# A change to a kernel

A Trainium2 kernel in raw Bass. Each change is traced through the code before it is run; then its result is given, and at the end why.

## The inputs

From the reference program:

~~~python
kernel_name = 'mk_flamingo_gated_d2_seqx_r4_af06a6'
~~~

The reference program's inputs, by name, type and shape:

~~~text
x: float32 [2, 1024, 256]
ctx_2048: float32 [2, 77, 512]
mask_BxS2_if0: int32 [2, 77]
g_xattn: float32 [2]
g_ffn: float32 [2]
L0_xattn_W_in: float32 [256, 256]
L0_xattn_b_in: float32 [256]
L0_xattn_g_res: float32 [256]
L0_xattn_g_init: float32 [512]
L0_ffn_Wr: float32 [256, 8]
L0_ffn_br: float32 [8]
L0_ffn_W1: float32 [8, 256, 1024]
L0_ffn_b1: float32 [8, 1024]
L0_ffn_W2: float32 [8, 1024, 256]
L0_ffn_b2: float32 [8, 256]
L1_xattn_w_qkv: float32 [768, 256]
L1_xattn_w_proj: float32 [256, 256]
L1_xattn_b_proj: float32 [256]
L1_ffn_gate_w: float32 [32, 256]
L1_ffn_w1: float32 [32, 256, 192]
L1_ffn_w3: float32 [32, 256, 192]
L1_ffn_w2: float32 [32, 192, 256]
L1_ffn_e_bias: float32 [32]
~~~

## The kernel

This version passes the check below. Parts that the changes do not touch are left out, as marked.

~~~python
from contextlib import ExitStack, contextmanager
import numpy as np
import concourse.bass as bass
from concourse import mybir
F32 = mybir.dt.float32
BF16 = mybir.dt.bfloat16
F16 = mybir.dt.float16
U32 = mybir.dt.uint32
I32 = mybir.dt.int32
ALU = mybir.AluOpType
ACT = mybir.ActivationFunctionType
AX = mybir.AxisListType
P = 128
B, S, D = 2, 1024, 256
DK = D // P
NTOK = B * S
NTILE = NTOK // P
TPB = S // P
CL, CD = 77, 512
# ... lines 20 to 29 left out
NGRP = B * HEADS // GH
# ... lines 31 to 34 left out
XCH = 4
CNTB, DEPB = 4, 3
QROWS = len(QB) * HD
AROWS = QROWS + 3
LN_EPS = 1e-5
RMS_EPS = 1e-5
# ... lines 41 to 80 left out
def moments(ch, nc, stats, n, mean, var, ve, tmp, eps):
    v = nc.vector
    v.tensor_tensor(tmp[0], stats[:, :, 1], stats[:, :, 4], ALU.add)
    v.tensor_tensor(tmp[1], stats[:, :, 1], stats[:, :, 4], ALU.subtract)
    ch(v.tensor_tensor(tmp[2], stats[:, :, 2], stats[:, :, 5], ALU.add))
    v.tensor_scalar(mean, tmp[0], 0.5, None, ALU.mult)
    ch(v.tensor_tensor(tmp[3], tmp[1], tmp[1], ALU.mult))
    ch(v.tensor_scalar(tmp[2], tmp[2], 1.0 / n, None, ALU.mult))
    ch(v.scalar_tensor_tensor(var, tmp[3], 0.25, tmp[2], ALU.mult, ALU.add))
    ch(v.tensor_scalar(ve, var, eps, None, ALU.add))
def make_env(nc, ctx, a, out):
    e = Memory()
    e.nc, e.a, e.out = nc, a, out
    def sb(name, shape, dt=F32):
        return ctx.enter_context(nc.sbuf_tensor(name, shape, dt))
# ... lines 96 to 100 left out
    e.w0_in, e.w13_early, e.w13_in, e.w2_in = (ctx.enter_context(nc.semaphore(n)) for n in ("w0_in", "w13_early", "w13_in", "w2_in"))
# ... lines 102 to 110 left out
    e.stats = sb("stats", [P, NTILE, 6])
    e.mean = sb("mean", [P, NTILE])
    e.rstd = sb("rstd", [P, NTILE])
    e.shift = sb("shift", [P, NTILE])
    e.var = sb("var", [P, NTILE])
    e.ve = sb("ve", [P, NTILE])
    e.std = sb("std", [P, NTILE])
    e.tmp = sb("ln_tmp", [P, 4, NTILE])
# ... lines 119 to 131 left out
    e.ps = ctx.enter_context(nc.psum_tensor("ps", [P, 8, HB], F32))
# ... lines 133 to 135 left out
    e.y = [dram("y0", [NTOK * K0 + P, D]), dram("y1", [NT1 * P, D])]
    e.qp = dram("q_parts", [3, D, NTOK], BF16)
    e.kp = dram("k_parts", [3, D, B, KEYS], BF16)
    def carve(off, shape, dt=F32, base=e.arena):
        n = int(np.prod(shape))
        words = n * (2 if dt in (BF16, F16) else 4) // 4
        v = base[:].rearrange("p a b -> p (a b)") if len(base.shape) == 3 else base[:]
        v = v[:, off // 4: off // 4 + words]
        if dt != F32:
            v = v.bitcast(dt)
        if len(shape) == 2:
            v = v.rearrange("p (a b) -> p a b", b=shape[1])
        if len(shape) == 3:
            v = v.rearrange("p (a b c) -> p a b c", b=shape[1], c=shape[2])
        if len(shape) == 4:
            v = v.rearrange("p (a b c d) -> p a b c d", b=shape[1], c=shape[2], d=shape[3])
        return v
    e.carve = carve
    e.w1 = carve(W1_0, [2, DK, H0])
    e.w2 = carve(W2_0, [E0, HK0, D])
    e.w13 = carve(0, [E1, DK, 2 * I1])
    e.w2b = carve(W2_1, [E1, 2, D])
    e.raw = Memory()
    e.raw.wqkv = carve(RAW0, [6, D])
    e.raw.wproj = carve(RAW0 + 6 * D * 4, [DK, D])
    e.raw.gate = carve(RAW0 + (6 + DK) * D * 4, [D])
    e.raw.b1 = carve(RAW0 + (7 + DK) * D * 4, [P])
    o = e.b2_at = ARENA0_END
    e.b2bc = carve(o, [E0, D]); o += E0 * D * 4
    e.wqkv_at = o
    e.wqkvT = carve(o, [DK, 3 * D]); o += DK * 3 * D * 4
    e.ctx = carve(o, [B, CD])[0:CL]; o += B * CD * 4
    e.b1T = carve(o, [E0 * HK0]); o += E0 * HK0 * 4
    e.wr = carve(o, [DK, E0]); o += DK * E0 * 4
    e.br = carve(o, [E0]); o += E0 * 4
    e.free0 = o
    e.dep = carve(o, [B, D]); o += B * D * 4
    e.plug = carve(o, [NTOK], BF16); o += NTOK * 2
    e.winT = carve(o, [DK, D]); o += DK * D * 4
    e.free1 = o
    o = TOP
    e.wprojT = carve(o, [DK, D]); o += DK * D * 4
    e.bproj = carve(o, [D]); o += D * 4
    e.gateT = carve(o, [DK, E1])
    return e
def prepare(e):
    nc, a, ps = e.nc, e.a, e.ps
    sem = e.sem
    ctx_in, win_in, gates_in = sem("ctx_in"), sem("win_in"), sem("gates_in")
    e.small_in = sem("small_in")
    x_in = [sem(f"x_in{c}") for c in range(XCH)]
    patch_consts, ident_set, decay_set = sem("patch_consts"), sem("ident_set"), sem("decay_set")
    tr_raw, tr_done = sem("prep_tr_raw"), sem("prep_tr_done")
    pool_step, dve_step = sem("prep_pool_step"), sem("prep_dve_step")
    var_ready, std_ready = sem("prep_var"), sem("prep_std")
    u_ready, lens_ready, bidx_raw = sem("u_ready"), sem("lens_ready"), sem("bidx_raw")
    begun_ready = sem("begun_ready")
    room = [[e.arena, e.free1, TOP], [e.scr, 0, NTILE * D * 4], [e.small, 0, P * 4]]
    def buf(shape, dt=F32):
        size = int(np.prod(shape)) * (2 if dt == BF16 else 4)
        for part in room:
            if part[1] + size <= part[2]:
                part[1] += size
                return e.carve(part[1] - size, shape, dt, base=part[0])
        raise ValueError("no room for " + str(shape))
    u = buf([B, D])[0:CL]
    win = buf([DK, D])
    ginit = buf([D])[0:CL]; gres = buf([DK]); g4 = buf([4])
    tri = buf([CL])[0:CL]
    earlier = buf([CL])[0:CL]
    ones = buf([CL])[0:CL]
    tdec = buf([CL])[0:CL]
    lens_i = buf([B]).bitcast(I32)[0:CL]; lens = buf([B])[0:CL]; lens_bc = buf([B, CL])[0:CL]
    BC = B * CL
    bidx = buf([BC + B])[0:CL]
    copies = buf([B])[0:CL]; inside = buf([B])[0:CL]; counts = buf([B])[0:CL]
    counts_bc = buf([B, CL], BF16)[0:CL]
    cs = buf([B, 6])[0:CL]; cm = buf([8, B])[0:CL]
    begun = e.ysb[:].rearrange("p a b -> p (a b)").bitcast(BF16).rearrange("p (b t) -> p b t", b=B)[0:CL]
    iota_t = e.xg[:].rearrange("p a b -> p (a b)")[0:CL, 0:S]
# ... lines 216 to 222 stand in the diff
            turn.append((win[:, et, dk * P:(dk + 1) * P], P, e.winT[:, dk, et * P:(et + 1) * P], gres[:, dk:dk + 1]))
    dt = float(-np.log(-np.expm1(np.float32(-PATCH_EPS)).astype(np.float32)).astype(np.float32))
    bcoef = float(np.exp(np.float32(-PATCH_EPS)))
    decay = [bcoef * float(np.exp(-dt * k)) for k in range(CL)]
    decay = [w for w in decay if np.float32(w) > 0]
    with nc.Block() as block:
        @block.sync
# ... lines 230 to 244 stand in the diff
                (e.bin[0:CL, :], a["L0_xattn_b_in"].partition_broadcast(CL)),
            ):
                load(dst, src, win_in)
        @block.gpsimd
        def _(pool):
            ch = Chain(pool, pool_step)
            g = nc.gpsimd
            g.memset(ones, 1.0)
            g.memset(tri, 1.0)
            ch(g.memset(earlier, 1.0))
            g.affine_select(out=tri, in_=tri, compare_op=ALU.is_ge, fill=0.0, base=0, pattern=[[1, CL]], channel_multiplier=-1)
            g.affine_select(out=earlier, in_=earlier, compare_op=ALU.is_gt, fill=0.0, base=0, pattern=[[-1, CL]], channel_multiplier=1)
            g.iota(iota_t, pattern=[[1, S]], base=0, channel_multiplier=0, allow_small_or_imprecise_dtypes=True)
            g.drain().then_inc(patch_consts, 1)
            g.memset(e.ident[:], 0.0)
            ch(g.memset(tdec, 0.0))
            g.affine_select(out=e.ident[:], in_=e.ident[:], compare_op=ALU.not_equal, fill=1.0, base=0, pattern=[[-1, P]], channel_multiplier=1).then_inc(ident_set, 1)
            for k, w in enumerate(decay):
                ch(g.affine_select(out=tdec, in_=tdec, compare_op=ALU.not_equal, fill=w, base=-k, pattern=[[1, CL]], channel_multiplier=-1))
            pool.sem_inc(decay_set, 1)
            g.memset(e.identb[:], 0.0)
            g.memset(e.not_earlier[:], 0.0)
            g.memset(e.token_u[:], 0)
            ch(g.memset(e.onesb[:], 1.0))
            g.affine_select(out=e.identb[:], in_=e.identb[:], compare_op=ALU.not_equal, fill=1.0, base=0, pattern=[[-1, P]], channel_multiplier=1)
            g.affine_select(out=e.not_earlier[:], in_=e.not_earlier[:], compare_op=ALU.is_gt, fill=-1.0, base=0, pattern=[[1, P]], channel_multiplier=-1)
            g.iota(e.iota[:], pattern=[[1, P]], base=0, channel_multiplier=0, allow_small_or_imprecise_dtypes=True)
            g.iota(e.iota_p[:], pattern=[[0, 1]], base=0, channel_multiplier=1, allow_small_or_imprecise_dtypes=True)
        @block.tensor
        def _(pe):
            def turns(first, end):
                for n in range(first, end):
                    src, rows = turn[n][0:2]
                    if n >= NTR:
                        pe.wait_ge(tr_done, n - NTR + 1)
                    nc.tensor.transpose(ps[:, TRB + n % NTR, 0:rows], src, e.ident[0:rows, 0:rows]).then_inc(tr_raw, 1)
            pe.wait_ge(lens_ready, B)
# ... lines 282 to 290 stand in the diff
            for b in range(B):
# ... lines 292 to 297 stand in the diff
                for n in range(first, end):
                    rows, dst, scale = turn[n][1:]
                    act.wait_ge(tr_raw, n + 1)
                    if scale is None:
                        nc.scalar.activation(dst, ps[:, TRB + n % NTR, 0:rows], ACT.Copy).then_inc(tr_done, 1)
                    else:
# ... lines 304 to 335 stand in the diff
            ch(v.tensor_reduce(copies, same, AX.X, ALU.add))
            ch(v.scalar_tensor_tensor(counts, copies, 0.0, inside, ALU.is_equal, ALU.mult))
# ... lines 338 to 367 stand in the diff
        (e.wr, a["L0_ffn_Wr"].rearrange("(k p) e -> p k e", p=P)),
        (e.br, a["L0_ffn_br"].partition_broadcast(P)),
        (raw.wqkv, a["L1_xattn_w_qkv"].rearrange("(k p) d -> p k d", p=P)),
        (raw.wproj, a["L1_xattn_w_proj"].rearrange("(k p) d -> p k d", p=P)),
        (raw.gate[0:E1, :], a["L1_ffn_gate_w"]),
        (raw.b1[0:E0 * HK0, :], a["L0_ffn_b1"].rearrange("e (k p) -> (e k) p", p=P)),
        (e.ebias[:], a["L1_ffn_e_bias"].partition_broadcast(P)),
        (e.bproj, a["L1_xattn_b_proj"].partition_broadcast(P)),
    ):
        eng.dma_start(dst, src, allow_slow_non_contiguous=True).then_inc(e.small_in, 16)
N_SMALL = 8
W2_EARLY = 5
def load_w2_first(e, eng, ex):
    eng.dma_start(e.w2[:, ex], e.a["L0_ffn_W2"][ex].rearrange("(k p) d -> p k d", p=P)).then_inc(e.w0_in, 16)
def load_b2(e, eng):
    eng.dma_start(e.b2bc, e.a["L0_ffn_b2"].rearrange("e d -> (e d)").partition_broadcast(P).rearrange("p (e d) -> p e d", d=D)).then_inc(e.w0_in, 16)
def later_turns(e):
    turn, raw = [], e.raw
    for dk in range(DK):
        for et in range(6):
            turn.append((raw.wqkv[:, et, dk * P:(dk + 1) * P], P, e.wqkvT[:, dk, et * P:(et + 1) * P]))
        for et in range(DK):
            turn.append((raw.wproj[:, et, dk * P:(dk + 1) * P], P, e.wprojT[:, dk, et * P:(et + 1) * P]))
        turn.append((raw.gate[0:E1, dk * P:(dk + 1) * P], E1, e.gateT[:, dk, :]))
    turn.append((raw.b1[0:E0 * HK0, :], E0 * HK0, e.b1T))
    return turn
def depool_mixer(e):
    nc, ps, sem = e.nc, e.ps, e.sem
    xn_ready, xT_raw, xT_ready = sem("mix_xn_ready"), sem("mix_xT_raw"), sem("mix_xT_ready")
    mixed_raw, x_new = sem("mix_raw"), sem("mix_x_new")
    oh_ready, step, dep_taken = sem("mix_oh_ready"), sem("mix_step"), sem("mix_dep_taken")
    U = 4
    LAG = 3
    xn = e.carve(0, [U, D], base=e.scr)
    xT = e.carve(U * D * 4, [U, DK, P], base=e.scr)
    oh = e.carve(2 * U * D * 4, [U, P], base=e.scr)
    with nc.Block() as block:
        @block.sync
        def _(sp):
            load_small(e, sp)
            for ex in range(W2_EARLY):
                load_w2_first(e, sp, ex)
        @block.vector
        def _(dve):
            v = nc.vector
            ch = Chain(dve, step)
            v.tensor_tensor(e.dep[0:CL], ps[0:CL, DEPB, :].rearrange("p (b d) -> p b d", b=B), e.bin[0:CL].unsqueeze(1).broadcast_to([CL, B, D]), ALU.add).then_inc(dep_taken, 1)
            for b in range(B):
                ch(v.tensor_scalar(e.plug[0:CL, b * S:(b + 1) * S], ps[0:CL, CNTB + 2 * b:CNTB + 2 * b + 2, :].rearrange("p a b -> p (a b)"), -1.0, 0.0, ALU.add, ALU.max))
            def patch(i):
                v.tensor_scalar(oh[0:CL, i % U, :], e.plug[0:CL, i * P:(i + 1) * P], e.iota_p[0:CL, :], None, ALU.is_equal).then_inc(oh_ready, 1)
            for i in range(U):
                patch(i)
            for i in range(NTILE + 1):
                if i < NTILE:
                    dve.wait_ge(mixed_raw, i + 1)
                    v.scalar_tensor_tensor(e.x[:, i, :], ps[:, U + i % U, 0:D], e.tg[:, 0:1], e.x[:, i, :], ALU.mult, ALU.add).then_inc(x_new, 1)
                if i + U < NTILE:
                    patch(i + U)
                if i >= 1:
                    dve.wait_ge(x_new, i)
                    v.bn_stats(e.stats[:, i - 1, :], e.x[:, i - 1, :])
        @block.tensor
        def _(pe):
            for i in range(NTILE + LAG):
                if i < NTILE:
                    pe.wait_ge(xn_ready, i + 1)
                    if i == DEPB:
                        pe.wait_ge(dep_taken, 1)
                    if i >= U:
                        pe.wait_ge(xT_ready, i - U + 1)
                    for k in range(DK):
                        last = nc.tensor.transpose(ps[:, i % U, k * P:(k + 1) * P], xn[:, i % U, k * P:(k + 1) * P], e.ident[:])
                    last.then_inc(xT_raw, 1)
                if i >= LAG:
                    j = i - LAG
                    pe.wait_ge(xT_ready, j + 1)
                    pe.wait_ge(oh_ready, j + 1)
                    if j >= U:
                        pe.wait_ge(x_new, j - U + 1)
# ... lines 448 to 451 left out
        def _(act):
            for i in range(NTILE + 2):
                if i < NTILE:
                    if i >= U:
                        act.wait_ge(xT_raw, i - U + 1)
                    nc.scalar.activation(xn[:, i % U, :], e.x[:, i, :], ACT.Identity, scale=e.rstd[:, i:i + 1], bias=e.shift[:, i:i + 1]).then_inc(xn_ready, 1)
# ... lines 458 to 463 left out
def router(e, layer):
    nc, ps, sem = e.nc, e.ps, e.sem
# ... lines 466 to 470 left out
    var_ready, std_ready, rstd_ready = (sem(nm + n) for n in ("var", "std", "rstd"))
# ... lines 472 to 476 left out
    with nc.Block() as block:
        @block.vector
        def _(dve):
            v = nc.vector
            ch = Chain(dve, step)
            moments(ch, nc, e.stats, D, e.mean[:], e.var[:], e.ve[:], [e.tmp[:, n, :] for n in range(4)], LN_EPS)
            v.engine_nop().then_inc(var_ready, 1)
            dve.wait_ge(std_ready, 1)
            ch(v.reciprocal(e.rstd[:], e.std[:]))
            v.scalar_tensor_tensor(e.shift[:], e.mean[:], -1.0, e.rstd[:], ALU.mult, ALU.mult).then_inc(rstd_ready, 1)
            if layer == 0:
                dve.wait_ge(e.small_in, 16 * N_SMALL)
            for i in range(NTILE):
                dve.wait_ge(lg_raw, i + 1)
                if layer == 0:
                    v.tensor_tensor(e.logits[:, i, :], ps[:, U + i % U, 0:ne], e.br, ALU.add).then_inc(lg_done, 1)
# ... lines 493 to 495 left out
        def _(act):
            def norm(i):
# ... lines 498 to 500 left out
                nc.scalar.activation(xn[:, i % R, :], e.x[:, i, :], ACT.Identity, scale=e.rstd[:, i:i + 1], bias=e.shift[:, i:i + 1]).then_inc(xn_ready, 1)
            act.wait_ge(var_ready, 1)
            nc.scalar.activation(e.std[:], e.ve[:], ACT.Sqrt).then_inc(std_ready, 1)
# ... lines 504 to 539 left out
def route(e, layer):
    nc, ps, sem = e.nc, e.ps, e.sem
# ... lines 542 to 548 left out
    TRB, NTR = 4, 3
# ... lines 550 to 571 left out
    tiles_i = buf([ne]).bitcast(I32); tiles = buf([ne]); upto = buf([ne]); start = buf([ne]); below = buf([ne])
# ... lines 573 to 591 left out
    with nc.Block() as block:
# ... lines 593 to 610 left out
        def _(act):
            for n, (src, rows, dst) in enumerate(turn):
                act.wait_ge(tr_raw, n + 1)
                nc.scalar.activation(dst, ps[:, TRB + n % NTR, 0:rows], ACT.Copy).then_inc(tr_done, 1)
# ... lines 615 to 636 left out
        def _(dve):
            v = nc.vector
            ch = Chain(dve, step)
            if layer == 1:
                v.engine_nop().then_inc(act_in, 1)
                dve.wait_ge(act_out, 1)
                ch(v.tensor_scalar(sig, sig, 1.0, None, ALU.add))
                ch(v.reciprocal(sig, sig))
                ch(v.tensor_tensor(sel, sig, e.ebias[:].unsqueeze(1).broadcast_to([P, NTILE, ne]), ALU.add))
# ... lines 646 to 651 left out
            if layer == 0:
                ch(v.tensor_tensor(w, top[:, :, 0:kk], bc(top[:, :, 0], kk), ALU.subtract))
                v.engine_nop().then_inc(act_in, 1)
# ... lines 655 to 658 left out
            for k in range(1, kk - 1):
                ch(v.tensor_tensor(maskb, maskb if k > 1 else chosen[:, 0], chosen[:, k], ALU.add))
            v.tensor_tensor(maskb, maskb if kk > 2 else chosen[:, 0], chosen[:, kk - 1], ALU.add).then_inc(mask_ready, 1)
            if layer == 0:
                dve.wait_ge(act_out, 1)
                ch(v.tensor_reduce(tot, w, AX.X, ALU.add))
                ch(v.reciprocal(tot, tot))
                ch(v.scalar_tensor_tensor(e.gate[:, :, 0:kk], w, e.tg[:, 2:3], bc(tot, kk), ALU.mult, ALU.mult))
# ... lines 667 to 670 left out
            ch(v.tensor_tensor_scan(flat(upto_i), flat(carry), flat(place), 0.0, ALU.mult, ALU.add))
            ch(v.tensor_scalar(tiles_i, upto_i[:, :, NTILE - 1], float(P - 1), None, ALU.add))
            ch(v.tensor_scalar(tiles_i, tiles_i, 7, None, ALU.logical_shift_right))
            v.memset(below, 1.0)
            ch(v.tensor_copy(tiles, tiles_i))
            ch(v.tensor_tensor_scan(upto, below, tiles, 0.0, ALU.mult, ALU.add))
            ch(v.tensor_tensor(start, upto, tiles, ALU.subtract))
            ch(v.tensor_tensor(place, ps[:, 0, 0:N].rearrange("p (i e) -> p i e", e=ne), upto_i.rearrange("p e i -> p i e"), ALU.add))
            ch(v.scalar_tensor_tensor(place, start.unsqueeze(1).broadcast_to([P, NTILE, ne]), float(P), place, ALU.mult, ALU.add))
            for k in range(kk):
                ch(v.tensor_tensor(work, chosen[:, k], place, ALU.mult))
                ch(v.tensor_reduce(slot[:, :, k], work, AX.X, ALU.add))
# ... lines 683 to 687 left out
            ch(v.tensor_scalar(minus_part, part_i, -1.0, None, ALU.mult))
            v.engine_nop().then_inc(parts_ready, 1)
# ... lines 690 to 693 left out
            for t in range(TURNS):
# ... lines 695 to 698 left out
                for u in range(WA[t % 2], W):
                    v.tensor_scalar(row_is[t % 2][:, u, :], e.iota[:], pf[:, q + u:q + u + 1], rf[:, q + u:q + u + 1], ALU.is_equal, ALU.mult).then_inc(col_ready, 1)
            ch(v.tensor_scalar(below, upto, e.iota_p[:], None, ALU.is_le))
            ch(v.tensor_reduce(first, below, AX.X, ALU.add))
# ... lines 703 to 705 left out
            if layer == 0:
                v.tensor_scalar(none, row, 0.0, spare, ALU.is_equal, ALU.mult)
            ch(v.tensor_scalar(row_i, row, -1.0, None, ALU.add))
            if layer == 0:
                v.scalar_tensor_tensor(e.row_u[:], none, -1.0, row, ALU.add, ALU.add)
# ... lines 711 to 714 left out
        def _(pe):
            for n, (src, rows, dst) in enumerate(turn):
                if n >= NTR:
                    pe.wait_ge(tr_done, n - NTR + 1)
                nc.tensor.transpose(ps[:, TRB + n % NTR, 0:rows], src, e.ident[0:rows, 0:rows]).then_inc(tr_raw, 1)
# ... lines 720 to 774 left out
def experts0(e):
    nc, ps, sem = e.nc, e.ps, e.sem
# ... lines 777 to 791 left out
    with nc.Block() as block:
# ... lines 793 to 856 left out
        def _(dve):
            v = nc.vector
            def out(j, r, turn, fresh):
# ... lines 860 to 864 left out
                v.tensor_tensor(e.ysb[:, r, :], ps[:, YB + r % 2, 0:D], e.b2bc[:, ex, :], ALU.add).then_inc(y_ready, 1)
# ... lines 866 to 869 left out
            def body(j, r, turn, first, last):
# ... lines 871 to 874 left out
                for k in range(HALF, HK0):
                    v.tensor_scalar(hT[:, r % 2, k, :], chunk(r, k), e.b1T[:, bass.ds(ex * HK0 + k, 1)], 0.0, ALU.add, ALU.max).then_inc(high_ready, 1)
# ... lines 877 to 885 left out
def experts1(e):
    nc, ps, sem = e.nc, e.ps, e.sem
# ... lines 888 to 903 left out
    with nc.Block() as block:
# ... lines 905 to 974 left out
        def _(dve):
# ... lines 976 to 985 left out
            def body(j, r, turn, first, last):
# ... lines 987 to 989 left out
                v.tensor_tensor(act_in[:, r % 2], ps[:, GB + r % 2, I1:2 * I1], silu[:, r % 2], ALU.mult).then_inc(a_ready, 1)
# ... lines 991 to 1008 left out
def combine(e, layer):
# ... lines 1010 to 1019 left out
    with nc.Block() as block:
        if layer == 0:
            @block.sync
            def _(sp):
                y = e.y[0][0:NTOK * kk, :].rearrange("(k i p) d -> p i k d", k=kk, p=P)
                def load(t):
                    for u in range(U):
                        i = t * U + u
                        if not isinstance(t, int):
                            sp.wait_ge(added, i - (U - 1))
                        sp.dma_start(yg[:, u, :, :], y[:, i, :, :]).then_inc(got[u], 16)
                load(0)
                with sp.Fori(1, TURNS) as t:
                    load(t)
# ... lines 1034 to 1044 left out
        def _(dve):
            v = nc.vector
            if last_layer:
# ... lines 1048 to 1052 left out
                for k in range(kk):
                    ins = v.tensor_tensor(scores[:, k].rearrange("p (i e) -> p i e", e=E1), e.chosen[:, k], e.sig, ALU.mult)
                ch(ins)
                for k in range(kk):
                    ins = v.tensor_reduce(w[:, :, k], scores[:, k].rearrange("p (i e) -> p i e", e=E1), AX.X, ALU.add)
                ch(ins)
                ch(v.tensor_reduce(tot, w, AX.X, ALU.add))
                ch(v.reciprocal(tot, tot))
                ch(v.scalar_tensor_tensor(e.gate[:], w, e.tg[:, 3:4], tot.unsqueeze(2).broadcast_to([P, NTILE, kk]), ALU.mult, ALU.mult))
            with dve.Fori(0, TURNS) as t:
                for pair in range(0, U, 2):
                    for k in range(kk):
                        for u in (pair, pair + 1):
# ... lines 1066 to 1070 left out
                            v.scalar_tensor_tensor(e.x[:, i, :], yg[:, u, k, :], e.gate[:, i, k:k + 1], e.x[:, i, :],
                                                   ALU.mult, ALU.add).then_inc(step if k < kk - 1 else added, 1)
                    if not last_layer:
                        for u in (pair, pair + 1):
                            i = t * U + u
                            dve.wait_ge(added, i + 1)
                            v.bn_stats(e.stats[:, i, :], e.x[:, i, :])
# ... lines 1078 to 1085 left out
def attention_buffers(e):
# ... lines 1087 to 1098 left out
    v_at = ATT0 + B * MT * D * 4
    e.v_all = place(ATT0, v_at)([B, MT, D])
# ... lines 1101 to 1115 left out
def project_qkv(e):
    nc, ps, sem, a = e.nc, e.ps, e.sem, e.a
    step, var_ready, std_ready, shift_ready = (sem("qkv_" + n) for n in ("step", "var", "std", "shift"))
# ... lines 1119 to 1130 left out
    with nc.Block() as block:
# ... lines 1132 to 1149 left out
        def _(pe):
            for n in range(4):
                nc.tensor.transpose(ps[:, UB + n, 0:CL], e.ctx[:, n // DK, (n % DK) * P:(n % DK + 1) * P], e.ident[0:CL, 0:CL]).then_inc(unit_raw, 1)
# ... lines 1153 to 1181 left out
        def _(act):
            act.wait_ge(var_ready, 1)
            nc.scalar.activation(e.std[:], e.ve[:], ACT.Sqrt).then_inc(std_ready, 1)
            def norm(c):
                for u in range(U):
# ... lines 1187 to 1189 left out
                    nc.scalar.activation(e.xn_a[:, u, :], e.x[:, i, :], ACT.Identity, scale=e.rstd[:, i:i + 1], bias=e.shift[:, i:i + 1]).then_inc(xn_ready, 1)
# ... lines 1191 to 1221 left out
        def _(dve):
            v = nc.vector
            ch = Chain(dve, step)
            moments(ch, nc, e.stats, D, e.mean[:], e.var[:], e.ve[:], [e.tmp[:, n, :] for n in range(4)], LN_EPS)
            v.engine_nop().then_inc(var_ready, 1)
            dve.wait_ge(std_ready, 1)
            ch(v.reciprocal(e.rstd[:], e.std[:]))
            v.scalar_tensor_tensor(e.shift[:], e.mean[:], -1.0, e.rstd[:], ALU.mult, ALU.mult).then_inc(shift_ready, 1)
            for b in range(B):
                v.tensor_copy(e.v_all[0:CL, b, 0, :], e.ctx[:, b, D:2 * D])
            def left(c, w):
                for n in range(4):
# ... lines 1234 to 1236 left out
                    v.scalar_tensor_tensor(e.left[:, n, 0:w], ps[:, UB + n, 0:w], SCALE[n // DK] if c >= 0 else 1.0, e.parts[c % 2][:, n, 0, 0:w],
                                           ALU.mult, ALU.subtract).then_inc(left1, 1)
# ... lines 1239 to 1263 left out
def batch_of(g):
    return g // (NGRP // B), g % (NGRP // B)
def load_group(e, sp, g, u):
# ... lines 1267 to 1269 left out
    for n, (cq, ck) in enumerate(zip(QB, KB)):
        rows = slice(n * HD, (n + 1) * HD)
# ... lines 1272 to 1291 left out
def attend(e):
    nc, ps, sem = e.nc, e.ps, e.sem
# ... lines 1294 to 1332 left out
    def odds_at(s, first, last):
        for which in split_at(s - 1, first, last):
            yield "turn", which, 0
        for pos, which, n in maxima_at(s, first, last):
            if n % (2 * GH) == 2 * GH - 1:
                yield "ctx", which, n // (2 * GH)
# ... lines 1339 to 1354 left out
    with nc.Block() as block:
# ... lines 1356 to 1375 left out
        def _(pool):
# ... lines 1377 to 1389 left out
            def negate(g, c):
                pool.wait_ge(rows_max, g * 2 + (1 + c))
                pool.sem_inc(carrier, 1)
                ch(g_.tensor_scalar(e.rest, e.row_max, -1.0, None, ALU.mult))
                ch(g_.tensor_scalar(e.neg[:, 0], e.rest, 1.0, None, ALU.mult))
                ch(g_.tensor_tensor(e.rest, e.rest, e.neg[:, 0], ALU.subtract))
                ch(g_.tensor_scalar(e.neg[:, 1], e.rest, 1.0, None, ALU.mult))
                g_.tensor_tensor(e.neg[:, 2], e.rest, e.neg[:, 1], ALU.subtract).then_inc(neg_ready, 1)
            def normalise(b, gg, c, count):
                pool.wait_ge(half_inverted, count)
                pool.sem_inc(carrier, 1)
                for t in range(HT):
                    ins = g_.tensor_tensor(e.att[:, b * TPB + (c * HT + t), bass.ds(gg * (GH * HD), GH * HD)].rearrange("p (h r) -> p h r", h=GH),
                                           e.sums[:, t, :, 0:HD], e.rec[:, t, :].unsqueeze(2).broadcast_to([P, GH, HD]), ALU.mult)
# ... lines 1404 to 1432 left out
        def _(pe):
# ... lines 1434 to 1492 left out
            def body(g, u, first, last):
# ... lines 1494 to 1496 left out
                for s in range(STEPS):
# ... lines 1498 to 1526 left out
                    for what, which, n in odds_at(s, first, last):
                        if what == "ctx":
# ... lines 1529 to 1574 left out
        def _(dve):
# ... lines 1576 to 1592 left out
            def invert(count, use):
# ... lines 1594 to 1596 left out
                v.reciprocal(e.rec, e.sums[:, :, :, HD]).then_inc(half_inverted, 1)
            def turned(g, c):
# ... lines 1599 to 1602 left out
                v.engine_nop().then_inc(misc_done, 1)
            def body(g, u, first, last):
                odds.at(misc_before(g))
                before = maxima_before(g)
                for s in range(STEPS):
# ... lines 1608 to 1622 left out
                    for what, which, n in order:
# ... lines 1624 to 1626 left out
                        if what == "ctx":
# ... lines 1628 to 1644 left out
def project_out(e):
    nc, ps, sem, a = e.nc, e.ps, e.sem, e.a
# ... lines 1647 to 1650 left out
    with nc.Block() as block:
# ... lines 1652 to 1682 left out
        def _(dve):
            v = nc.vector
            for i in range(NTILE + 2):
                if i < NTILE:
                    dve.wait_ge(o_raw, i + 1)
                    v.tensor_tensor(sums[:, i, :], ps[:, U + i % U, 0:D], e.bproj, ALU.add).then_inc(biased, 1)
                if 0 < i <= NTILE:
                    dve.wait_ge(biased, i)
                    v.scalar_tensor_tensor(e.x[:, i - 1, :], sums[:, i - 1, :], e.tg[:, 1:2], e.x[:, i - 1, :], ALU.mult, ALU.add).then_inc(x_new, 1)
                if i >= 2:
                    dve.wait_ge(x_new, i - 1)
                    v.bn_stats(e.stats[:, i - 2, :], e.x[:, i - 2, :])
def flamingo_block(nc, out, **inputs):
    with ExitStack() as ctx:
        e = make_env(nc, ctx, inputs, out)
# ... lines 1698 to 1708 left out
def kernel(**inputs):
# ... lines 1710 to 1714 left out
    out = nc.dram_tensor("out", (B, S, D), F32, kind="ExternalOutput").ap()
    flamingo_block(nc, out, **aps)
    return run_bass_kernel_spmd(nc, [arrays], core_ids=[0]).results[0]["out"]
~~~

## The check

Each version is built for the chip and then run in the instruction-level simulator with its race detector on. The run must end, and the outputs must be finite and agree with the reference within bounds. A version can fail by a data race, a semaphore race, a deadlock, NaN or inf, wrong values, a read of memory that it has not written, or a refusal by the build. The simulator fills memory that was never written with NaN and refuses most reads of bytes that still belong to an earlier tile.

## Change 1, to the kernel above

~~~diff
--- before.py
+++ after.py
@@ -216,7 +216,7 @@
     NTR, BIB, TRB = 3, CNTB, 0
     N_CTX, N_WIN = 3, 3
     wrap = ps[0:CL, BIB + 1, 0:BC + B]
-    same = ps[0:CL, TRB, 0:BC].rearrange("p (b q) -> p b q", b=B)
+    same = ps[0:CL, CNTB + 2, 0:BC].rearrange("p (b q) -> p b q", b=B)
     turn = []
     for dk in range(DK):
         for et in range(DK):
@@ -230,15 +230,15 @@
         def _(sp):
             def load(dst, src, loaded):
                 sp.dma_start(dst, src, allow_slow_non_contiguous=True).then_inc(loaded, 16)
+            x = a["x"].rearrange("b (t p) d -> p (b t) d", p=P)
+            for c in range(XCH):
+                tiles = slice(c * NTILE // XCH, (c + 1) * NTILE // XCH)
+                load(e.x[:, tiles], x[:, tiles], x_in[c])
             load(lens_i, a["mask_BxS2_if0"].rearrange("b s -> s b"), ctx_in)
             load(e.ctx, a["ctx_2048"].rearrange("b s d -> s b d"), ctx_in)
             load(ginit, a["L0_xattn_g_init"][0:D].partition_broadcast(CL), ctx_in)
             load(g4[:, 0:2], a["g_xattn"].partition_broadcast(P), gates_in)
             load(g4[:, 2:4], a["g_ffn"].partition_broadcast(P), gates_in)
-            x = a["x"].rearrange("b (t p) d -> p (b t) d", p=P)
-            for c in range(XCH):
-                tiles = slice(c * NTILE // XCH, (c + 1) * NTILE // XCH)
-                load(e.x[:, tiles], x[:, tiles], x_in[c])
             for dst, src in (
                 (win, a["L0_xattn_W_in"].rearrange("(k p) d -> p k d", p=P)),
                 (gres, a["L0_xattn_g_res"].rearrange("(k p) -> p k", p=P)),
@@ -282,9 +282,6 @@
             for b in range(B):
                 nc.tensor.matmul(ps[0:CL, BIB, b * CL:(b + 1) * CL], lens_bc[:, b, :], tri, start=True, stop=True)
             nc.tensor.matmul(ps[0:CL, BIB, BC:BC + B], tri, lens, start=True, stop=True).then_inc(bidx_raw, 1)
-            pe.wait_ge(decay_set, 1)
-            pe.wait_ge(u_ready, B)
-            nc.tensor.matmul(ps[0:CL, DEPB, :], tdec, u.rearrange("p b d -> p (b d)"), start=True, stop=True)
             pe.wait_ge(ident_set, 1)
             pe.wait_ge(win_in, 16 * N_WIN)
             turns(0, len(turn))
@@ -292,6 +289,9 @@
                 pe.wait_ge(begun_ready, b + 1)
                 for h in range(S // HB):
                     nc.tensor.matmul(ps[0:CL, CNTB + 2 * b + h, :], counts_bc[:, b, :], begun[:, b, h * HB:(h + 1) * HB], start=True, stop=True)
+            pe.wait_ge(decay_set, 1)
+            pe.wait_ge(u_ready, B)
+            nc.tensor.matmul(ps[0:CL, DEPB, :], tdec, u.rearrange("p b d -> p (b d)"), start=True, stop=True)
         @block.scalar
         def _(act):
             def copies(first, end):
@@ -304,32 +304,37 @@
                         nc.scalar.activation(dst, ps[:, TRB + n % NTR, 0:rows], ACT.Copy, scale=scale).then_inc(tr_done, 1)
             act.wait_ge(gates_in, 32)
             nc.scalar.activation(e.tg[:], g4, ACT.Tanh)
-            act.wait_ge(var_ready, 1)
-            nc.scalar.activation(cm[:, 6, :], cm[:, 5, :], ACT.Sqrt).then_inc(std_ready, 1)
             act.wait_ge(win_in, 16 * N_WIN)
             copies(0, len(turn))
             for n in range(2):
-                act.wait_ge(var_ready, 2 + n)
+                act.wait_ge(var_ready, 1 + n)
                 nc.scalar.activation(e.std[:], e.ve[:], ACT.Sqrt).then_inc(std_ready, 1)
+            act.wait_ge(var_ready, 3)
+            nc.scalar.activation(cm[:, 6, :], cm[:, 5, :], ACT.Sqrt).then_inc(std_ready, 1)
         @block.vector
         def _(dve):
             ch = Chain(dve, dve_step)
             v = nc.vector
+            for i in range(NTILE):
+                if i % (NTILE // XCH) == 0:
+                    dve.wait_ge(x_in[i // (NTILE // XCH)], 16)
+                v.bn_stats(e.stats[:, i, :], e.x[:, i, :])
             dve.wait_ge(ctx_in, 16 * N_CTX)
             ch(v.tensor_copy(lens, lens_i))
             dve.wait_ge(patch_consts, 1)
             for b in range(B):
                 v.tensor_scalar(lens_bc[:, b, :], ones, lens[:, b:b + 1], None, ALU.mult).then_inc(lens_ready, 1)
+            t = [e.tmp[:, n, :] for n in range(4)]
+            moments(ch, nc, e.stats, D, e.mean[:], e.var[:], e.ve[:], t, LN_EPS)
+            v.engine_nop().then_inc(var_ready, 1)
             for b in range(B):
-                ch(v.bn_stats(cs[:, b, :], e.ctx[:, b, :]))
-            c = [cm[:, n, :] for n in range(8)]
-            moments(ch, nc, cs, CD, c[4], c[5], c[6], c[0:4], RMS_EPS)
-            ch(v.tensor_tensor(c[0], c[4], c[4], ALU.mult))
-            v.tensor_tensor(c[5], c[0], c[6], ALU.add).then_inc(var_ready, 1)
+                v.bn_stats(cs[:, b, :], e.ctx[:, b, :])
             dve.wait_ge(bidx_raw, 1)
             ch(v.tensor_scalar(bidx, ps[0:CL, BIB, 0:BC + B], -1.0, None, ALU.add))
             ch(v.tensor_scalar(wrap, bidx, 0.0, float(S), ALU.is_lt, ALU.mult))
             ch(v.tensor_tensor(bidx, bidx, wrap, ALU.add))
+            def begin(b):
+                v.tensor_scalar(begun[:, b, :], iota_t, bidx[:, BC + b:BC + b + 1], None, ALU.is_ge).then_inc(begun_ready, 1)
             for b in range(B):
                 v.scalar_tensor_tensor(same[:, b, :], bidx[:, b * CL:(b + 1) * CL], bidx[:, BC + b:BC + b + 1], earlier, ALU.is_equal, ALU.mult)
             ch(v.tensor_scalar(inside, bidx[:, BC:BC + B], 0.0, None, ALU.is_ge))
@@ -338,30 +343,24 @@
             for b in range(B):
                 v.tensor_scalar(counts_bc[:, b, :], ones, counts[:, b:b + 1], None, ALU.mult)
             dve.wait_ge(std_ready, 1)
-            ch(v.reciprocal(c[7], c[6]))
-            for b in range(B):
-                v.scalar_tensor_tensor(u[:, b, :], e.ctx[:, b, 0:D], cm[:, 7, b:b + 1], ginit, ALU.mult, ALU.mult).then_inc(u_ready, 1)
-            def begin(b):
-                v.tensor_scalar(begun[:, b, :], iota_t, bidx[:, BC + b:BC + b + 1], None, ALU.is_ge).then_inc(begun_ready, 1)
-            for i in range(NTILE):
-                if i % (NTILE // XCH) == 0:
-                    dve.wait_ge(x_in[i // (NTILE // XCH)], 16)
-                v.bn_stats(e.stats[:, i, :], e.x[:, i, :])
-            ch(v.memset(e.tmp[:, 0, :], 0.0))
-            t = [e.tmp[:, n, :] for n in range(4)]
-            moments(ch, nc, e.stats, D, e.mean[:], e.var[:], e.ve[:], t, LN_EPS)
-            v.engine_nop().then_inc(var_ready, 1)
-            begin(0)
-            dve.wait_ge(std_ready, 2)
             ch(v.reciprocal(e.rstd[:], e.std[:]))
             ch(v.tensor_tensor(e.tmp[:, 0, :], e.rstd[:], e.rstd[:], ALU.mult))
             ch(v.tensor_tensor(e.tmp[:, 1, :], e.tmp[:, 0, :], e.var[:], ALU.mult))
             v.tensor_scalar(e.ve[:], e.tmp[:, 1, :], RMS_EPS, None, ALU.add).then_inc(var_ready, 1)
+            begin(0)
+            c = [cm[:, n, :] for n in range(8)]
+            moments(ch, nc, cs, CD, c[4], c[5], c[6], c[0:4], RMS_EPS)
+            ch(v.tensor_tensor(c[0], c[4], c[4], ALU.mult))
+            v.tensor_tensor(c[5], c[0], c[6], ALU.add).then_inc(var_ready, 1)
             begin(1)
-            dve.wait_ge(std_ready, 3)
+            dve.wait_ge(std_ready, 2)
             ch(v.reciprocal(e.tmp[:, 2, :], e.std[:]))
             ch(v.tensor_tensor(e.rstd[:], e.rstd[:], e.tmp[:, 2, :], ALU.mult))
-            ch(v.scalar_tensor_tensor(e.shift[:], e.mean[:], -1.0, e.rstd[:], ALU.mult, ALU.mult))
+            v.scalar_tensor_tensor(e.shift[:], e.mean[:], -1.0, e.rstd[:], ALU.mult, ALU.mult)
+            dve.wait_ge(std_ready, 3)
+            ch(v.reciprocal(c[7], c[6]))
+            for b in range(B):
+                v.scalar_tensor_tensor(u[:, b, :], e.ctx[:, b, 0:D], cm[:, 7, b:b + 1], ginit, ALU.mult, ALU.mult).then_inc(u_ready, 1)
 def load_small(e, eng):
     a, raw = e.a, e.raw
     for dst, src in (
~~~

### Trace

1. The hunks in order.
   - `same` moves from bank `TRB`=0 to bank `CNTB + 2`=6.
   - The sync queue issues the four `x` loads before the `ctx_in` and `gates_in` loads.
   - On PE the `DEPB`=3 matmul, with its waits on `decay_set` and `u_ready`, moves behind the turns and the count matmuls.
   - On ACT, `var_ready` 1 and 2 now serve `e.ve`→`e.std`, and 3 serves `cm` 5→6, after `copies`.
   - On DVE, `bn_stats` of `e.x` comes first, the token moments come before the `bidx` work, the context moments and `u` come late, the memset of `e.tmp` is gone, `ch` is dropped from `e.shift` and from the `cs` `bn_stats`, and `begin` is defined earlier.

2. Bank of `same`. PE turns n=0..3 write banks 0,1,2,0 and no longer wait on `u_ready`, so bank 0 would be exposed. Who uses bank 6? Of the prepare matmuls, BIB is bank 4, turns are 0..2, DEPB is 3, and counts are 4,5 (b=0) and 6,7 (b=1). The count matmul into 6 waits `begun_ready` ≥ 2, which `begin(1)` gives. The reduce into `copies` reads `same` under `ch` well before that. The size is 154 fp32, inside one 512-word bank. ACT reads only banks 0..2.

3. Banks 4 and 5. The matmuls in bank 4 end with `.then_inc(bidx_raw, 1)`, and DVE waits for it before reading. `wrap` in bank 5 is written and read under `ch`. PE rewrites 4 and 5 only after `begun_ready` ≥ 1, raised by `begin(0)` after all those chained reads. `tensor_tensor(bidx, bidx, wrap)` has one PSUM input, which is legal.

4. Loads. Each `x` chunk has its own semaphore, and DVE waits 16 at i=0,4,8,12 (NTILE=16). `ctx_in` still gets 3 loads and `gates_in` 2. No wait relies on queue order.

5. Removed memset with `ch`: did it fence `e.stats`? The last `bn_stats` (i=15) now precedes `ch(v.tensor_copy(lens, lens_i))`. The Trainium skill's PSUM page calls VectorE's queue strict FIFO, and its VectorE page says a semaphore removes the stale same-engine read. That chained copy, plus the `lens_bc` instructions, sits between the writes and `moments`. The memset's data is not needed: `moments` writes `tmp[0]` to `tmp[3]` before reading each.

6. `cs` without `ch`. Its reader is the late `moments(ch, nc, cs, ...)`, with the chained `bidx` instructions between. `c` is defined before that call, and `cm` 7 is written by the reciprocal before `u` reads it.

7. `var_ready`/`std_ready` by value.
   - DVE nop → 1, after the chained `ve`. ACT writes `e.std`, std_ready 1. DVE reads it under `ch`, then rewrites `e.ve` with inc → 2; ACT's first read of `e.ve` is over, since `std_ready` 1 was met.
   - ACT at 2 overwrites `e.std`; DVE's read of it completed before that increment. std_ready 2.
   - DVE may reach 3 before ACT tests 2. Is that harmful? The third increment follows `begin(0)` and work on `cm`; `e.ve` and `e.std` are untouched. All increments come from one engine in order, and the waits are ≥.
   - ACT at 3 reads `cm` 5 and writes `cm` 6. DVE's last read of `c[6]` is the instruction that raises 3. The reciprocal of `c[6]` waits `std_ready` 3.

8. Cycle? ACT reaches its first Sqrt only after `copies(0, 4)`, which needs four transposes. Those need `lens_ready` 2, `ident_set` and `win_in`; `lens_ready` needs `ctx_in` and `patch_consts`, all ahead of DVE's first `std_ready` wait. Turn 3 waits `tr_done` 1, given by ACT's copy 0. PE's `begun_ready` waits come from DVE, which needs nothing more from PE after `bidx_raw`. `u_ready` 2 comes last from DVE and PE waits for it last. No cycle.

9. `counts_bc` is unchained, but before `begin(0)` stand three chained instructions and the `e.ve` write. The `begun_ready` increment therefore follows its completion. `iota_t` was drained before `patch_consts`, which DVE waited for.

10. `e.shift` without `ch`: it reads `e.rstd` after a chained write. ACT reads shift in the next Block. Chained `c[7]` follows it, so its write is complete before `u`. The dep matmul carries no increment; its reader is DVE in the next Block, just as the count matmuls, last before the change, had none. The Block code is not printed. `tdec` is covered by `decay_set`, `u` by `u_ready`.

11. Values: `c[5]` = mean² + (var + eps), then sqrt, reciprocal, `u`; the formula is unchanged. The token path keeps its order rstd, var·rstd², second sqrt, product, shift.

12. Weighing: no fault was found. The riskiest new access is `same` in bank 6 against the b=1 count matmul, closed by `pe.wait_ge(begun_ready, b + 1)`. Next is the lost fence on `e.stats`, closed by `ch(v.tensor_copy(lens, lens_i))`. The forecast is a pass.

Verdict before the run: it passes the check (chance of passing: 92 in 100).

### Result

The version passed the check. It also gave the right result on a Trainium2 chip.

## Why change 1 passed

A near version failed with a data race:

~~~text
PsumBankConflict: PSUM bank conflict (core 0): DVE WRITE(ps) and the earlier PE WRITE(ps) both use PSUM bank 0, partitions 0-31, and nothing orders them: the earlier instruction is PE instruction #7 and engine DVE is only synchronized with PE instructions through #3.
Prior Instruction I-170 :  PE Matmult wait:S[prep_tr_done]>=1 out=[dt.float32@ps_set:[[4096, 128], [1, 128]]] in=[dt.float32@ident_set:[[128, 128], [1, 128]], dt.float32@scratch_set+384:[[4096, 128], [1, 128]]] start_tensor_calc=True stop_tensor_calc=True is_transpose=True tile_size=(128, 128) tile_position=(0, 0)  update:S[prep_tr_raw]++1
[cut]
~~~

From that version to this one:

~~~diff
--- before.py
+++ after.py
@@ -217,5 +217,5 @@
     N_CTX, N_WIN = 3, 3
     wrap = ps[0:CL, BIB + 1, 0:BC + B]
-    same = ps[0:CL, TRB, 0:BC].rearrange("p (b q) -> p b q", b=B)
+    same = ps[0:CL, CNTB + 2, 0:BC].rearrange("p (b q) -> p b q", b=B)
     turn = []
     for dk in range(DK):
~~~

The easiest place to break was `same`. The passing kernel before this change held it in bank 0, which transposes n=0 and n=3 also write. There, `pe.wait_ge(u_ready, B)` stood ahead of `turns(0, len(turn))`, and DVE raised `u_ready` only after its chained reads of `same`. ACT's `copies` also came after `var_ready` 1, but DVE raised that before it wrote `same`, so that wait did not protect bank 0. The change moves the wait on `u_ready` behind the turns, so with `same` in bank 0 nothing would order that bank between PE and DVE.

The near version kept `TRB` and shows this. PE issues three matmuls before the turns, so PE #7 is transpose n=3, the one waiting `prep_tr_done>=1`, in bank 0. DVE is synchronised only through #3, the matmul that raises `bidx_raw`. The cut message does not print the DVE instruction, but DVE writes `ps` in this Block only through `wrap`, in bank 5, and `same`, so it is the write to `same`.

`same = ps[0:CL, CNTB + 2, 0:BC]` moves it to bank 6. PE's only use of that bank in this Block is the first b=1 count matmul, behind `pe.wait_ge(begun_ready, b + 1)` with value 2. `begin(1)` gives that after the chained reduce has read `same`.

The message and the Trainium skill's PSUM page agree on the deciding rule: two engines on one bank and quadrant must be ordered, whatever the addresses.

The trace in hindsight. The forecast was right. Step 2 decided it: it saw that bank 0 would be exposed without the wait on `u_ready`, then tied bank 6 to `begun_ready` 2. One sentence of step 8 is false as worded: after `bidx_raw` DVE still needs PE indirectly, because `begin(0)` stands behind `std_ready` 1, which ACT gives only after `copies` and so after PE's four transposes. Those transposes precede PE's `begun_ready` waits, so the step's conclusion of no cycle holds. The pass also settles for this version the doubts of steps 5, 6, 7 and 10 over the lost `ch` fences, the renumbered `var_ready` values and the dep matmul moved last. Step 10 rested partly on Block code that is not printed, and steps 5, 6 and 9 on `Chain`, whose body is left out too.

To carry over. When a wait on PE or ACT is moved behind other work, list each PSUM bank that work reads or writes and check whether the moved wait was what kept another engine's scratch in that bank apart.
